# A change to a kernel

A Trainium2 kernel in raw Bass. Each change is traced through the code before it is run; then its result is given, and at the end why.

## The inputs

The reference program's inputs, by name, type and shape:

~~~text
x: float32 [8, 128, 128]
ctx_1024: float32 [8, 128, 128]
g_xattn: float32 [1]
g_ffn: float32 [1]
L0_xattn_Wq: float32 [128, 128]
L0_xattn_bq: float32 [128]
L0_xattn_Wk: float32 [128, 128]
L0_xattn_bk: float32 [128]
L0_xattn_Wv: float32 [128, 128]
L0_xattn_bv: float32 [128]
L0_xattn_Wo: float32 [128, 128]
L0_xattn_bo: float32 [128]
L0_ffn_gate_w: float32 [16, 128]
L0_ffn_gate_bias: float32 [16]
L0_ffn_w1: float32 [16, 96, 128]
L0_ffn_w2: float32 [16, 128, 96]
L0_ffn_w3: float32 [16, 96, 128]
L0_ffn_ws1: float32 [96, 128]
L0_ffn_ws2: float32 [128, 96]
L0_ffn_ws3: float32 [96, 128]
~~~

## The kernel

This version passes the check below. Parts that the changes do not touch are left out, as marked.

~~~python
from contextlib import ExitStack
import numpy as np
import concourse.bass as bass
from concourse import mybir
F32 = mybir.dt.float32
F32R = mybir.dt.float32r
BF16 = mybir.dt.bfloat16
ALU = mybir.AluOpType
ACT = mybir.ActivationFunctionType
AX_X = mybir.AxisListType.X
B, S, D = 8, 128, 128
H = 16
DK = D // H
NT = B * S
# ... lines 15 to 20 stand in the diff
TOP_G, TOP_E = 2, 4
SCALE = 2.5
EPS = 1e-5
PARTS = 3
SLOTS = {"q": (0, 0, 0, 1, 1, 2), "k": (0, 1, 2, 0, 1, 0)}
NS = len(SLOTS["q"])
KROWS = NS * DK
MROWS = KROWS + PARTS
NBLK = NE * NI // 128 + 1
SENT, MASKED, TAKEN = -3e38, -1e38, 3e38
def rows_of(k):
    return (NE * NI, NE * NI + NI) if k == 0 else ((k - 1) * 128, k * 128)
def flamingo(nc, x, k_pack, ctxT1, w_pack, vectors, w13T, w2T, out):
    with ExitStack() as stack:
        def sb(name, shape, dt=F32):
# ... lines 36 to 43 stand in the diff
        xb_sb = sb("xb_sb", [128, B, D])
        xn_sb = sb("xn_sb", [128, B, D])
# ... lines 46 to 52 stand in the diff
        gb_sb, gates = vec_sb[:, 2 * D:2 * D + NE], vec_sb[:, 2 * D + NE:2 * D + NE + 2]
        tg = sb("tg", [128, 2])
        w13_sb = sb("w13_sb", [128, 2, NE * NI + NI])
        w13hi = sb("w13hi", [128, 2, NE * NI + NI], F32R)
        w13lo = sb("w13lo", [128, 2, NE * NI + NI], F32R)
# ... lines 58 to 66 stand in the diff
        PT = sb("PT", [128, 2, H, S])
        negmax = sb("negmax", [128, 2, HP])
        maxrest = sb("maxrest", [128, 2, HP])
        maxpart = sb("maxpart", [128, 2, PARTS, HP], BF16)
        mT_sb = sb("mT_sb", [2 * PARTS * HP, 2, S], BF16)
        OA = sb("OA", [128, 4 * S])
        rden = sb("rden", [128, H])
        on_sb = sb("on_sb", [128, H, DK])
        onT = sb("onT", [128, S])
        stats = sb("stats", [128, B, 6])
        mv = sb("mv", [128, B, 2])
        lnv, rstd = sb("lnv", [128, B]), sb("rstd", [128, B])
        nt = sb("nt", [128, 3, B])
        x2T = sb("x2T", [128, HT])
        x2hi = [sb(f"x2hi{h}", [128, HT], F32R) for h in range(NHALF)]
        x2lo = [sb(f"x2lo{h}", [128, HT], F32R) for h in range(NHALF)]
        eneg = sb("eneg", [128, HB, NE])
        score = sb("score", [128, HB, NE])
# ... lines 85 to 90 left out
        masked = sb("masked", [128, HB, NE + TOP_E])
        top8 = sb("top8", [128, HB, 8])
        taken = sb("taken", [128, HB, NE + TOP_E])
        wsel = sb("wsel", [128, HB, NE])
        wsum = sb("wsum", [128, 3, HB])
        comb = sb("comb", [128, HB, NE])
        combrest = sb("combrest", [128, HB, NE])
        combpart = sb("combpart", [128, HB, PARTS, NE], BF16)
        combT = [sb(f"combT{h}", [PARTS * NE, HT], BF16) for h in range(NHALF)]
        sel = sb("sel", [PARTS * NE, NE, NI], BF16)
        hact = PT[:, 0, 0:12, :].rearrange("p (i c) q -> p i (c q)", i=3)
        silu = PT[:, 1, 0:8, :].rearrange("p (i c) q -> p i (c q)", i=2)
        su = PT[:, 1, 8:16, :].rearrange("p (i c) q -> p i (c q)", i=2)
# ... lines 104 to 114 stand in the diff
        pool_step, dve_step = sem("pool_step"), sem("dve_step")
# ... lines 116 to 123 stand in the diff
        s1_done, max_read = sem("s1_done"), sem("max_read")
        parts_done, mt_done, mt_copied = sem("parts_done"), sem("mt_done"), sem("mt_copied")
        m_in = [sem("m_in0"), sem("m_in1")]
        s2_done, exp_done, pv_done, oa_ready = (sem("s2_done"), sem("exp_done"), sem("pv_done"),
                                                sem("oa_ready"))
        ot_done, on_ready, onT_done, onT_ready = (sem("ot_done"), sem("on_ready"), sem("onT_done"),
                                                  sem("onT_ready"))
        wo_done, x2_done = sem("wo_done"), sem("x2_done")
        x2T_ps, x2T_copied, x2hi_ready, x2lo_ready = (sem("x2T_ps"), sem("x2T_copied"),
                                                      sem("x2hi_ready"), sem("x2lo_ready"))
        logit_done, eneg_ready, comb_ready = sem("logit_done"), sem("eneg_ready"), sem("comb_ready")
        combT_ps, combT_ready = sem("combT_ps"), sem("combT_ready")
        g_done, u_done, c_done = sem("g_done"), sem("u_done"), sem("c_done")
        silu_done, u_read, h_done = sem("silu_done"), sem("u_read"), sem("h_done")
        hhi_done, hlo_done, hy_done = sem("hhi_done"), sem("hlo_done"), sem("hy_done")
# ... lines 139 to 150 stand in the diff
            return s - s // NBLK
        def wait_u_read(eng, s):
            if s >= 0 and s % NBLK:
# ... lines 154 to 185 stand in the diff
                for ph in range(2):
                    n = PARTS * HP
                    sp.dma_start(QS[h][64 * ph + KROWS:64 * ph + MROWS, :, ts],
                                 mT_sb[n * ph:n * ph + n, b % 2, :]).then_inc(m_in[b % 2], 16)
            for h in range(NHALF):
                sp.wait_ge(out_ready, h + 1)
                sp.dma_start(out[HB * h:HB * h + HB].rearrange("b s d -> s b d"),
                             o_sb[:, HB * h:HB * h + HB, :]).then_inc(out_sent, 16)
            sp.wait_ge(out_sent, 16 * NHALF)
        @block.gpsimd
        def _(pool):
            steps = [0]
            def step(ins):
                steps[0] += 1
                ins.then_inc(pool_step, 1)
                pool.wait_ge(pool_step, steps[0])
            step(pool.memset(identF[:, :], 0.0))
            pool.affine_select(out=identF[:, :], in_=identF[:, :], compare_op=ALU.not_equal, fill=1.0,
                               base=0, pattern=[[-1, 128]], channel_multiplier=1).then_inc(ident_ready, 1)
            pool.memset(KS[1][:, :, :].bitcast(F32), ONES2).then_inc(kones, 1)
            pool.wait_ge(ident_ready, 1)
            pool.tensor_copy(identB[:, :], identF[:, :]).then_inc(bident_ready, 1)
            step(pool.memset(v_pad[:, :, :, :], 0.0))
            pool.memset(v_pad[:, :, :, DK:DK + 1], 1.0).then_inc(vpad_ready, 1)
            pool.memset(masked[:, :, NE:NE + TOP_E], SENT).then_inc(consts, 1)
# ... lines 211 to 214 left out
            pool.wait_ge(vec_in, 16)
            pool.wait_ge(tanh_ready, 1)
            step(pool.tensor_scalar(bo_sb, bo_sb, tg[:, 0:1], None, ALU.mult))
            pool.wait_ge(x0_in, 16)
            pool.wait_ge(x1_in, 16)
            pool.tensor_tensor(xb_sb[:, :, :], x_sb[:, :, :],
# ... lines 221 to 227 stand in the diff
            step(pool.memset(sel[:, :, :], 0.0))
            for p in range(PARTS):
                ins = pool.affine_select(out=sel[:, :, :], in_=sel[:, :, :], compare_op=ALU.not_equal,
                                         fill=1.0, base=-NE * p, pattern=[[-1, NE], [0, NI]],
                                         channel_multiplier=1)
                if p < PARTS - 1:
                    step(ins)
                else:
                    ins.then_inc(sel_ready, 1)
            pool.wait_ge(w2_in, 32)
            pool.tensor_copy(w2hi[0:NI, 0, :], w2_sb[0:NI, 0, :])
            step(pool.tensor_copy(w2hi[:, 1:NBLK, :], w2_sb[:, 1:NBLK, :]))
            pool.tensor_tensor(w2lo[0:NI, 0, :], w2_sb[0:NI, 0, :], w2hi[0:NI, 0, :].bitcast(F32),
                               ALU.subtract)
            pool.tensor_tensor(w2lo[:, 1:NBLK, :], w2_sb[:, 1:NBLK, :],
                               w2hi[:, 1:NBLK, :].bitcast(F32), ALU.subtract).then_inc(wsplit, 1)
            def low_x2(h):
                pool.wait_ge(x2T_copied, h + 1)
                pool.wait_ge(x2hi_ready, h + 1)
                pool.tensor_tensor(x2lo[h][:, :], x2T[:, :], x2hi[h][:, :].bitcast(F32),
                                   ALU.subtract).then_inc(x2lo_ready, 1)
            low_x2(0)
            for s in range(2 * NBLK):
                r = rows_of(s % NBLK)
# ... lines 252 to 255 left out
                pool.tensor_tensor(hlo[0:n, s % 3, :], hact[0:n, s % 3, :],
                                   hhi[0:n, s % 3, :].bitcast(F32), ALU.subtract).then_inc(hlo_done, 1)
                if s == X2T_AT + 1:
                    low_x2(1)
        @block.scalar
        def _(act):
# ... lines 262 to 298 stand in the diff
            def move_maxima(b):
                act.wait_ge(mt_done, b + 1)
                if b >= 2:
                    act.wait_ge(m_in[b % 2], 32 * (b // 2))
                act.activation(mT_sb[:, b % 2, :], mT_ps, ACT.Copy).then_inc(mt_copied, 1)
            def exponentials(b, c):
                act.wait_ge(s2_done, 2 * b + c + 1)
                if b >= 2 and c == 0:
                    act.wait_ge(pv_done, b - 1)
                act.activation(PT[:, b % 2, :, :].rearrange("k (p h) q -> k p h q", p=2)
                               [:, :, 4 * c:4 * c + 4, :].rearrange("k p h q -> k p (h q)"),
                               ps[:, S2B:S2B + 2, :], ACT.Exp, scale=DK ** -0.5).then_inc(exp_done, 1)
            def move_values(b):
# ... lines 312 to 314 left out
                act.activation(OA[:, :], bank(OB), ACT.Copy).then_inc(oa_ready, 1)
            def move_onT(b):
                act.wait_ge(onT_done, b + 1)
                if b:
                    act.wait_ge(wo_done, b)
                act.activation(onT[:, :], bank(OB, S), ACT.Copy).then_inc(onT_ready, 1)
            def move_x2T(h):
                act.wait_ge(x2T_ps, h + 1)
                act.activation(x2hi[h][:, :], bank(MB), ACT.Copy).then_inc(x2hi_ready, 1)
# ... lines 324 to 326 left out
                act.activation(x2T[:, :], bank(MB), ACT.Copy).then_inc(x2T_copied, 1)
            def sigmoid_exp(h):
                act.wait_ge(logit_done, h + 1)
                act.activation(eneg[:, :, :], ps[:, MB, 0:HB * NE].rearrange("p (t e) -> p t e", e=NE),
                               ACT.Exp, scale=-1.0).then_inc(eneg_ready, 1)
            def move_combT(h):
                act.wait_ge(combT_ps, h + 1)
                act.activation(combT[h][:, :], combT_bank, ACT.Copy).then_inc(combT_ready, 1)
            for i in range(B + 3):
                if 1 <= i <= B:
# ... lines 337 to 354 stand in the diff
                n = r[1] - r[0]
                act.wait_ge(g_done, s + 1)
                wait_u_read(act, s - 2)
                act.activation(silu[0:n, s % 2, :], ps[0:n, GB + s % 2, :],
                               ACT.Silu).then_inc(silu_done, 1)
            def high_h(s):
                r = rows_of(s % NBLK)
# ... lines 362 to 365 left out
                act.activation(hhi[0:n, s % 3, :], hact[0:n, s % 3, :], ACT.Copy).then_inc(hhi_done, 1)
            def move_yT(h):
                act.wait_ge(hy_done, NBLK * (h + 1))
                if h:
                    act.wait_ge(y_ps, h)
                act.activation(yT[:, :], bank(YB), ACT.Copy).then_inc(yT_ready, 1)
            for s in range(2 * NBLK):
# ... lines 373 to 383 left out
                if s == NBLK + DOWN_LAG:
                    move_yT(0)
            high_h(2 * NBLK - 1)
            move_yT(1)
        @block.vector
        def _(dve):
            steps = [0]
            def step(ins):
                steps[0] += 1
                ins.then_inc(dve_step, 1)
                dve.wait_ge(dve_step, steps[0])
            dve.memset(KS[0][:, :, :].bitcast(F32), ONES2).then_inc(kones, 1)
            def ln_stats(src, b):
                return dve.bn_stats(stats[:, b, :], src[:, b, :])
            def ln_variance(cols):
                for b in range(cols.start, cols.stop):
# ... lines 400 to 439 stand in the diff
            def ln_all_stats(cols):
                for b in range(cols.start, cols.stop):
                    ins = ln_stats(x_sb, b)
# ... lines 443 to 467 stand in the diff
                if b:
                    dve.wait_ge(mt_done, b)
                step(dve.tensor_copy(maxpart[:, :, 0, :], negmax[:, :, :]))
                step(dve.tensor_tensor(maxrest[:, :, :], negmax[:, :, :], maxpart[:, :, 0, :],
                                       ALU.subtract))
                step(dve.tensor_copy(maxpart[:, :, 1, :], maxrest[:, :, :]))
                dve.tensor_tensor(maxpart[:, :, 2, :], maxrest[:, :, :], maxpart[:, :, 1, :],
                                  ALU.subtract).then_inc(parts_done, 1)
            def normalize(b):
                o = bank(TB).rearrange("q (h r) -> q h r", r=32)
# ... lines 478 to 480 left out
                step(dve.reciprocal(rden[:, :], o[:, :, DK]))
                if b:
                    dve.wait_ge(onT_done, b)
                dve.tensor_tensor(on_sb[:, :, :], o[:, :, 0:DK],
                                  rden[:, :].unsqueeze(2).broadcast_to([128, H, DK]),
                                  ALU.mult).then_inc(on_ready, 1)
            def residual(b):
# ... lines 488 to 494 stand in the diff
            def route_scores(h):
                dve.wait_ge(eneg_ready, h + 1)
                step(dve.tensor_scalar(eneg[:, :, :], eneg[:, :, :], 1.0, None, ALU.add))
                step(dve.reciprocal(score[:, :, :], eneg[:, :, :]))
                step(dve.tensor_tensor(biased[:, :, :], score[:, :, :],
                                       gb_sb.unsqueeze(1).broadcast_to([128, HB, NE]), ALU.add))
# ... lines 501 to 508 left out
                step(dve.tensor_tensor(gtop[:, 4, :], gtop[:, 0, :], gtop[:, 3, :], ALU.add))
            def route_groups():
                gs = gtop[:, 4, :].rearrange("p (t g) -> p t g", g=NG)
                other = gs.unsqueeze(2).broadcast_to([128, HB, NG, NG])
# ... lines 513 to 528 left out
            def route_top():
                for t in range(HB):
                    ins = dve.max(top8[:, t, :], masked[:, t, :])
                step(ins)
                step(dve.memset(top8[:, :, TOP_E:8], SENT))
                for t in range(HB):
                    ins = dve.match_replace(taken[:, t, :], top8[:, t, :], masked[:, t, :], TAKEN)
                step(ins)
            def route_weights(h):
                step(dve.scalar_tensor_tensor(wsel[:, :, :], taken[:, :, 0:NE], TAKEN / 2,
                                              score[:, :, :], ALU.is_ge, ALU.mult))
                step(dve.tensor_reduce(wsum[:, 0, :], wsel[:, :, :], AX_X, ALU.add))
                step(dve.tensor_scalar(wsum[:, 1, :], wsum[:, 0, :], 1e-20, None, ALU.add))
                step(dve.reciprocal(wsum[:, 2, :], wsum[:, 1, :]))
                step(dve.scalar_tensor_tensor(comb[:, :, :], wsel[:, :, :], SCALE,
                                              wsum[:, 2, :].unsqueeze(2).broadcast_to([128, HB, NE]),
# ... lines 545 to 547 left out
                step(dve.tensor_copy(combpart[:, :, 0, :], comb[:, :, :]))
                step(dve.tensor_tensor(combrest[:, :, :], comb[:, :, :], combpart[:, :, 0, :],
                                       ALU.subtract))
# ... lines 551 to 572 stand in the diff
                    route_groups()
                if i == HB + 5:
# ... lines 575 to 581 stand in the diff
                n = r[1] - r[0]
                dve.wait_ge(silu_done, s + 1)
                dve.wait_ge(u_done, s + 1)
# ... lines 585 to 587 left out
                if k == 0:
                    dve.tensor_tensor(hact[0:n, s % 3, :], silu[0:n, s % 2, :], ps[0:n, UB + s % 2, :],
                                      ALU.mult).then_inc(h_done, 1)
                else:
                    if s >= 2:
                        dve.wait_ge(h_done, s - 1)
                    dve.tensor_tensor(su[:, s % 2, :], silu[:, s % 2, :], ps[:, UB + s % 2, :],
# ... lines 595 to 597 left out
                    dve.tensor_tensor(hact[:, s % 3, :], su[:, s % 2, :], ps[:, CB + s % 2, :],
                                      ALU.mult).then_inc(h_done, 1)
            def finish(h):
                dve.wait_ge(y_ps, h + 1)
                dve.scalar_tensor_tensor(o_sb[:, HB * h:HB * h + HB, :].rearrange("p b d -> p (b d)"),
                                         bank(MB), tg[:, 1:2],
                                         x2_sb[:, HB * h:HB * h + HB, :].rearrange("p b d -> p (b d)"),
                                         ALU.mult, ALU.add).then_inc(out_ready, 1)
            for s in range(2 * NBLK):
# ... lines 607 to 615 left out
                if s == NBLK + DOWN_LAG + 1:
                    finish(0)
            finish(1)
        @block.tensor
        def _(pe):
# ... lines 621 to 673 stand in the diff
                    pe.wait_ge(exp_done, n)
                for i in range(4):
                    for ph in range(2):
                        hp = 4 * c + i
                        rows = slice(64 * ph, 64 * ph + MROWS)
                        ins = matmul(ps[:, S2B + ph, i * S:(i + 1) * S], KS[h][rows, hp, ts],
                                     QS[h][rows, hp, ts])
                ins.then_inc(s2_done, 1)
            def transpose_maxima(b):
# ... lines 683 to 689 stand in the diff
                    pe.wait_ge(on_ready, b - 2)
                pe.transpose(mT_ps, maxpart[:, :, :, :].rearrange("q p r h -> q (p r h)"),
                             identB[:, :]).then_inc(mt_done, 1)
            def values(b):
                pe.wait_ge(exp_done, 2 * b + 2)
# ... lines 695 to 701 stand in the diff
                        ins = matmul(ps[32 * j:32 * j + 32, OB, g * S:(g + 1) * S],
                                     v_pad[:, b, head, :], PT[:, b % 2, head, :])
                ins.then_inc(pv_done, 1)
            def transpose_values(b):
                pe.wait_ge(oa_ready, b + 1)
                pe.wait_ge(mt_copied, min(b + 3, B))
                if b:
                    pe.wait_ge(on_ready, b)
                for g in range(4):
                    ins = pe.transpose(ps[:, TB, g * S:(g + 1) * S], OA[:, g * S:(g + 1) * S],
                                       identF[:, :])
                ins.then_inc(ot_done, 1)
            def transpose_normalized(b):
                pe.wait_ge(on_ready, b + 1)
                pe.transpose(bank(OB, S), on_sb[:, :, :].rearrange("q h d -> q (h d)"),
# ... lines 717 to 725 stand in the diff
                for b in range(HB * h, HB * h + HB):
                    pe.wait_ge(xn_ready, B + b + 1)
                    ins = pe.transpose(ps[:, MB, (b % HB) * S:(b % HB + 1) * S], xn_sb[:, b, :],
                                       identF[:, :])
                ins.then_inc(x2T_ps, 1)
            def logits(h):
                pe.wait_ge(x2T_copied, h + 1)
                pe.wait_ge(x2hi_ready, h + 1)
                for t in range(HB):
                    ins = matmul(ps[:, MB, t * NE:(t + 1) * NE], x2T[:, t * S:(t + 1) * S], gw_sb)
                ins.then_inc(logit_done, 1)
            def transpose_comb(h):
                pe.wait_ge(comb_ready, h + 1)
                for t in range(HB):
# ... lines 740 to 768 stand in the diff
                return matmul(o, wlo, hi, start=False, stop=stop)
            def up(s):
                h, k = divmod(s, NBLK)
                r = rows_of(k)
                n = r[1] - r[0]
                cols = slice(*r)
# ... lines 775 to 780 left out
                split_product(ps[0:n, GB + s % 2, :], w13hi[:, 0, cols], w13lo[:, 0, cols],
                              x2hi[h][:, :], x2lo[h][:, :]).then_inc(g_done, 1)
                wait_u_read(pe, s - 2)
                split_product(ps[0:n, UB + s % 2, :], w13hi[:, 1, cols], w13lo[:, 1, cols],
# ... lines 785 to 796 left out
            def down(s):
# ... lines 798 to 806 left out
                split_product(bank(YB), w2hi[0:n, k, :], w2lo[0:n, k, :], hhi[0:n, s % 3, :],
                              hlo[0:n, s % 3, :], start=(k == 0), stop=(k == NBLK - 1)).then_inc(hy_done, 1)
            def transpose_y(h):
# ... lines 810 to 812 left out
                for t in range(HB):
                    ins = pe.transpose(ps[:, MB, t * D:(t + 1) * D], yT[:, t * S:(t + 1) * S],
                                       identF[:, :])
                ins.then_inc(y_ps, 1)
            for s in range(2 * NBLK + DOWN_LAG):
                if s < 2 * NBLK:
# ... lines 819 to 825 left out
                if s == COMBT_AT:
                    transpose_comb(1)
                if s == NBLK + DOWN_LAG + 1:
# ... lines 829 to 834 stand in the diff
           L0_xattn_Wv, L0_xattn_bv, L0_xattn_Wo, L0_xattn_bo, L0_ffn_gate_w, L0_ffn_gate_bias,
           L0_ffn_w1, L0_ffn_w2, L0_ffn_w3, L0_ffn_ws1, L0_ffn_ws2, L0_ffn_ws3):
    import concourse.bacc as bacc
    from concourse.bass_utils import run_bass_kernel_spmd
    def column(a):
        return np.asarray(a).reshape(D, 1)
    def side_by_side(*arrays):
        return np.ascontiguousarray(np.concatenate([np.asarray(a) for a in arrays], -1))
    def features_first(w, shared):
        return np.concatenate([np.asarray(w).reshape(NE * NI, D), np.asarray(shared)], 0).T
    ctxT = np.asarray(ctx_1024).reshape(NT, D).T
    w2 = np.transpose(np.asarray(L0_ffn_w2), (0, 2, 1)).reshape(NE * NI, D)
    w1, w3 = features_first(L0_ffn_w1, L0_ffn_ws1), features_first(L0_ffn_w3, L0_ffn_ws3)
# ... lines 848 to 855 stand in the diff
        "w13T": np.ascontiguousarray(np.stack([w1, w3], 1)),
        "w2T": np.ascontiguousarray(np.concatenate([w2, np.asarray(L0_ffn_ws2).T], 0)),
    }
    nc = bacc.Bacc("TRN2", target_bir_lowering=False, num_devices=1)
    args = [nc.dram_tensor(f"in_{n}", a.shape, mybir.dt.from_np(a.dtype), kind="ExternalInput").ap()
            for n, a in arrays.items()]
    out = nc.dram_tensor("out", (B, S, D), F32, kind="ExternalOutput").ap()
# ... lines 863 to 865 left out
~~~

## The check

Each version is built for the chip and then run in the instruction-level simulator with its race detector on. The run must end, and the outputs must be finite and agree with the reference within bounds. A version can fail by a data race, a semaphore race, a deadlock, NaN or inf, wrong values, a read of memory that it has not written, or a refusal by the build. The simulator fills memory that was never written with NaN and refuses most reads of bytes that still belong to an earlier tile.

## Change 1, to the kernel above

~~~diff
--- before.py
+++ after.py
@@ -15,6 +15,9 @@
 NHALF = 2
 HB = B // NHALF
 HT = NT // NHALF
+QT = NT // 4
+NQ = NT // QT
+QB = QT // S
 HP = H // 2
 NE, NI, NG = 16, 96, 4
 EG = NE // NG
@@ -36,8 +39,8 @@
             return stack.enter_context(nc.sbuf_tensor(name, shape, dt))
         def sem(name):
             return stack.enter_context(nc.semaphore(name))
-        k_sb = sb("k_sb", [128, D + 2 + HT])
-        ctx1_sb = sb("ctx1_sb", [128, HT])
+        k_sb = sb("k_sb", [128, D + 2 + QT])
+        ctx1_sb = sb("ctx1_sb", [128, NT - QT])
         w_sb = sb("w_sb", [128, 3 * D + NE])
         vec_sb = sb("vec_sb", [128, 2 * D + NE + 2])
         x_sb = sb("x_sb", [128, B, D])
@@ -46,7 +49,6 @@
         xnT = sb("xnT", [128, NT])
         x2_sb = sb("x2_sb", [128, B, D])
         wk_sb, bk_sb, bq_sb = k_sb[:, 0:D], k_sb[:, D:D + 1], k_sb[:, D + 1:D + 2]
-        ctx_sb = [k_sb[:, D + 2:D + 2 + HT], ctx1_sb[:, :]]
         wq_sb, wv_sb, wo_sb = w_sb[:, 0:D], w_sb[:, D:2 * D], w_sb[:, 2 * D:3 * D]
         gw_sb = w_sb[:, 3 * D:3 * D + NE]
         bv_sb, bo_sb = vec_sb[:, 0:D], vec_sb[:, D:2 * D]
@@ -58,9 +60,8 @@
         w2_sb = sb("w2_sb", [128, NBLK, D])
         w2hi, w2lo = sb("w2hi", [128, NBLK, D], F32R), sb("w2lo", [128, NBLK, D], F32R)
         identF, identB = sb("identF", [128, 128]), sb("identB", [128, 128], BF16)
-        full = sb("full", [128, HT])
-        rest = sb("rest", [128, HT])
-        part = {"q": sb("qpart", [128, NS, HT], BF16), "k": sb("kpart", [128, NS, HT], BF16)}
+        rest = sb("rest", [128, 2, QT])
+        part = {"q": sb("qpart", [128, 2, NS, QT], BF16), "k": sb("kpart", [128, 2, NS, QT], BF16)}
         QS = [sb(f"QS{h}", [128, HP, HT], BF16) for h in range(NHALF)]
         KS = [sb(f"KS{h}", [128, HP, HT], BF16) for h in range(NHALF)]
         v_pad = sb("v_pad", [128, B, H, 32])
@@ -104,11 +105,12 @@
         hhi, hlo = sb("hhi", [128, 3, HT], F32R), sb("hlo", [128, 3, HT], F32R)
         yT = sb("yT", [128, HT])
         o_sb = xb_sb
-        scr = {t: [nc.dram_tensor(f"scr_{t}{h}", [H * DK, NS * HT], BF16, kind="Internal").ap()
-                   for h in range(NHALF)] for t in "qk"}
+        scr = {t: [nc.dram_tensor(f"scr_{t}{c}", [H * DK, NS * QT], BF16, kind="Internal").ap()
+                   for c in range(NQ)] for t in "qk"}
         ps = stack.enter_context(nc.psum_tensor("ps", [128, 8, 512], F32))
         x0_in, x1_in, kp_in, ctx1_in = sem("x0_in"), sem("x1_in"), sem("kp_in"), sem("ctx1_in")
-        w_in, vec_in, w13_in, w2_in = sem("w_in"), sem("vec_in"), sem("w13_in"), sem("w2_in")
+        w_in, vec_in, w1_in, w3_in, w2_in = (sem("w_in"), sem("vec_in"), sem("w1_in"), sem("w3_in"),
+                                             sem("w2_in"))
         ident_ready, bident_ready, consts = sem("ident_ready"), sem("bident_ready"), sem("consts")
         vpad_ready, kones = sem("vpad_ready"), sem("kones")
         xb_ready, sel_ready, wsplit = sem("xb_ready"), sem("sel_ready"), sem("wsplit")
@@ -116,8 +118,8 @@
         tanh_ready = sem("tanh_ready")
         kproj, qproj, vproj = sem("kproj"), sem("qproj"), sem("vproj")
         proj_moved, slots_ready = sem("proj_moved"), sem("slots_ready")
-        scr_out = {t: [sem(f"scr_out_{t}{h}") for h in range(NHALF)] for t in "qk"}
-        stacked = {t: [sem(f"stacked_{t}{h}") for h in range(NHALF)] for t in "qk"}
+        scr_out = {t: [sem(f"scr_out_{t}{c}") for c in range(NQ)] for t in "qk"}
+        stacked = {t: [sem(f"stacked_{t}{c}") for c in range(NQ)] for t in "qk"}
         var_ready, rstd_guess = sem("var_ready"), sem("rstd_guess")
         xn_ready, xnT_ps, xnT_ready = sem("xn_ready"), sem("xnT_ps"), sem("xnT_ready")
         v_ready = sem("v_ready")
@@ -139,12 +141,16 @@
         yT_ready, y_ps, out_ready, out_sent = (sem("yT_ready"), sem("y_ps"), sem("out_ready"),
                                                sem("out_sent"))
         block = stack.enter_context(nc.Block())
-        S1B, S2B, OB, TB, YB, MB = 0, 2, 4, 5, 6, 7
+        S1B, S2B, OB, TB, YB, MB = (0, 6), 2, 4, 5, 6, 7
         GB, UB, CB = 0, 2, 4
         mT_ps = ps[0:2 * PARTS * HP, TB, 0:S // 2].bitcast(BF16)
         combT_bank = ps[0:PARTS * NE, MB, 0:HT // 2].bitcast(BF16)
         def bank(n, cols=512):
             return ps[:, n, 0:cols]
+        def ctxT(first, n):
+            if first < QT:
+                return k_sb[:, D + 2 + first:D + 2 + first + n]
+            return ctx1_sb[:, first - QT:first - QT + n]
         def tok(b):
             return b // HB, slice((b % HB) * S, (b % HB + 1) * S)
         def routed(s):
@@ -154,32 +160,44 @@
                 eng.wait_ge(u_read, routed(s))
             elif s >= 0:
                 eng.wait_ge(h_done, s + 1)
-        PROJ = [("k", 0), ("q", 0), ("k", 1), ("q", 1)]
+        PROJ = [(t, c) for c in range(NQ) for t in "kq"]
+        PROJ_BANK = {("k", 0): 0, ("q", 0): 1, ("k", 1): 4, ("q", 1): 5, ("k", 2): 3, ("q", 2): 4}
+        def proj_ps(t, c):
+            cols = slice(QT * (c == 3), QT * (c == 3) + QT)
+            return ps[:, PROJ_BANK[t, min(c, 2)], cols]
+        def gather(eng, n):
+            t, c = PROJ[n]
+            dst = QS if t == "q" else KS
+            cols = slice(QT * (c % 2), QT * (c % 2) + QT)
+            eng.wait_ge(scr_out[t][c], 16)
+            if t == "k":
+                eng.wait_ge(kones, 2)
+            for ph in range(2):
+                src = scr[t][c][HP * DK * ph:HP * DK * (ph + 1), :]
+                eng.dma_start(dst[c // 2][64 * ph:64 * ph + KROWS, :, cols],
+                              src.rearrange("(h d) (s t) -> (d s) h t", d=DK, s=NS)
+                              ).then_inc(stacked[t][c], 16)
         @block.sync
         def _(sp):
-            sp.dma_start(x_sb[:, 0:HB, :], x[0:HB].rearrange("b s d -> s b d")).then_inc(x0_in, 16)
+            sp.dma_start(x_sb[:, 0:QB, :], x[0:QB].rearrange("b s d -> s b d")).then_inc(x0_in, 16)
             sp.dma_start(k_sb[:, :], k_pack).then_inc(kp_in, 16)
-            sp.dma_start(x_sb[:, HB:B, :], x[HB:B].rearrange("b s d -> s b d")).then_inc(x1_in, 16)
+            sp.dma_start(x_sb[:, QB:B, :], x[QB:B].rearrange("b s d -> s b d")).then_inc(x1_in, 16)
             sp.dma_start(ctx1_sb[:, :], ctxT1).then_inc(ctx1_in, 16)
             def spread(n):
-                t, h = PROJ[n]
+                t, c = PROJ[n]
                 sp.wait_ge(slots_ready, n + 1)
-                sp.dma_start(scr[t][h], part[t][:, :, :].rearrange("p s t -> p (s t)"))\
-                    .then_inc(scr_out[t][h], 16)
-            def gather(n):
-                t, h = PROJ[n]
-                dst = QS if t == "q" else KS
-                sp.wait_ge(scr_out[t][h], 16)
-                if t == "k":
-                    sp.wait_ge(kones, 2)
-                for ph in range(2):
-                    src = scr[t][h][HP * DK * ph:HP * DK * (ph + 1), :]
-                    sp.dma_start(dst[h][64 * ph:64 * ph + KROWS, :, :],
-                                 src.rearrange("(h d) (s t) -> (d s) h t", d=DK, s=NS)
-                                 ).then_inc(stacked[t][h], 16)
-            for n in range(len(PROJ)):
+                sp.dma_start(scr[t][c], part[t][:, c % 2, :, :].rearrange("p s t -> p (s t)"))\
+                    .then_inc(scr_out[t][c], 16)
+            spread(0)
+            spread(1)
+            gather(sp, 0)
+            spread(2)
+            gather(sp, 1)
+            spread(3)
+            gather(sp, 2)
+            gather(sp, 3)
+            for n in range(4, len(PROJ)):
                 spread(n)
-                gather(n)
             for b in range(B):
                 h, ts = tok(b)
                 sp.wait_ge(mt_copied, b + 1)
@@ -221,7 +239,7 @@
                                bo_sb.unsqueeze(1).broadcast_to([128, B, D]),
                                ALU.add).then_inc(xb_ready, 1)
             for i in range(2):
-                pool.wait_ge(w13_in, 16)
+                pool.wait_ge((w1_in, w3_in)[i], 16)
                 step(pool.tensor_copy(w13hi[:, i, :], w13_sb[:, i, :]))
                 pool.tensor_tensor(w13lo[:, i, :], w13_sb[:, i, :], w13hi[:, i, :].bitcast(F32),
                                    ALU.subtract).then_inc(wsplit, 1)
@@ -262,37 +280,39 @@
             act.dma_start(w_sb[:, :], w_pack).then_inc(w_in, 16)
             act.dma_start(vec_sb[:, :], vectors.partition_broadcast(128)).then_inc(vec_in, 16)
             act.preload_act_table_set("natural_log_exp_and_others")
-            def move_projection(n, bias, proj_done, count, bank_no):
-                t, h = PROJ[n]
-                act.wait_ge(proj_done, count)
-                if n:
-                    act.wait_ge(slots_ready, n)
-                act.activation(full[:, :], bank(bank_no), ACT.Identity, bias=bias)
-                if n >= 2:
-                    act.wait_ge(scr_out[t][0], 16)
-                act.activation(part[t][:, 0, :], bank(bank_no), ACT.Identity,
-                               bias=bias).then_inc(proj_moved, 1)
+            def first_part(n):
+                t, c = PROJ[n]
+                act.wait_ge(kproj if t == "k" else qproj, min(c, 2) + 1)
+                if c >= 2:
+                    act.wait_ge(scr_out[t][c - 2], 16)
+                if c == 3:
+                    act.wait_ge(slots_ready, n - 1)
+                act.activation(part[t][:, c % 2, 0, :], proj_ps(t, c), ACT.Identity,
+                               bias=bk_sb if t == "k" else bq_sb).then_inc(proj_moved, 1)
             def guess_rstd(n, cols):
                 act.wait_ge(var_ready, n + 1)
                 act.activation(lnv[:, cols], nt[:, 0, cols], ACT.Ln).then_inc(rstd_guess, 1)
                 act.wait_ge(rstd_guess, 2 * n + 1)
                 act.activation(rstd[:, cols], lnv[:, cols], ACT.Exp, scale=-0.5).then_inc(rstd_guess, 1)
-            def move_xnT(h):
-                act.wait_ge(xnT_ps, h + 1)
-                act.activation(xnT[:, HT * h:HT * h + HT], bank(2 + h), ACT.Copy).then_inc(xnT_ready, 1)
-            guess_rstd(0, slice(0, HB))
+            def move_xnT(n):
+                cols = XN_COLS[n]
+                act.wait_ge(xnT_ps, n + 1)
+                act.activation(xnT[:, cols], bank(2 + n % 2, cols.stop - cols.start),
+                               ACT.Copy).then_inc(xnT_ready, 1)
+            guess_rstd(0, slice(0, QB))
+            act.dma_start(w13_sb[:, 0, :], w13T[:, 0, :]).then_inc(w1_in, 16)
             act.wait_ge(kp_in, 16)
-            move_projection(0, bk_sb, kproj, 1, 0)
             move_xnT(0)
-            guess_rstd(1, slice(HB, B))
-            move_projection(1, bq_sb, qproj, 1, 4)
+            first_part(0)
+            guess_rstd(1, slice(QB, B))
+            first_part(1)
+            first_part(2)
             move_xnT(1)
-            move_projection(2, bk_sb, kproj, 2, 1)
-            move_projection(3, bq_sb, qproj, 2, 5)
-            act.dma_start(w13_sb[:, :, :], w13T).then_inc(w13_in, 16)
-            act.dma_start(w2_sb[:, 1:NBLK, :],
-                          w2T[0:NE * NI, :].rearrange("(k p) n -> p k n", p=128)).then_inc(w2_in, 16)
-            act.dma_start(w2_sb[0:NI, 0, :], w2T[NE * NI:NE * NI + NI, :]).then_inc(w2_in, 16)
+            first_part(3)
+            move_xnT(2)
+            for n in range(4, len(PROJ)):
+                first_part(n)
+            act.dma_start(w13_sb[:, 1, :], w13T[:, 1, :]).then_inc(w3_in, 16)
             act.wait_ge(vec_in, 16)
             act.activation(tg[:, :], gates, ACT.Tanh).then_inc(tanh_ready, 1)
             act.preload_act_table_set("natural_log_exp_and_others")
@@ -337,18 +357,24 @@
                     move_maxima(i - 1)
                 if i == HB + 3:
                     guess_rstd(2, slice(0, HB))
+                if 2 <= i < B + 2:
+                    exponentials(i - 2, 0)
                 if i >= 3:
                     move_values(i - 3)
                 if i == HB + 4:
                     move_x2T(0)
                 if 2 <= i < B + 2:
-                    exponentials(i - 2, 0)
+                    exponentials(i - 2, 1)
                 if i >= 3:
                     move_onT(i - 3)
-                if 2 <= i < B + 2:
-                    exponentials(i - 2, 1)
                 if i == HB + 4:
                     sigmoid_exp(0)
+                if i == 2:
+                    for n in range(4, len(PROJ)):
+                        gather(act, n)
+                    act.dma_start(w2_sb[:, 1:NBLK, :], w2T[0:NE * NI, :]
+                                  .rearrange("(k p) n -> p k n", p=128)).then_inc(w2_in, 16)
+                    act.dma_start(w2_sb[0:NI, 0, :], w2T[NE * NI:NE * NI + NI, :]).then_inc(w2_in, 16)
             guess_rstd(3, slice(HB, B))
             def silus(s):
                 r = rows_of(s % NBLK)
@@ -400,40 +426,41 @@
                     ins = dve.bn_aggr(mv[:, b, :], stats[:, b, :])
                 step(ins)
                 dve.tensor_scalar(nt[:, 0, cols], mv[:, cols, 1], EPS, None, ALU.add).then_inc(var_ready, 1)
-            def ln_apply(n, src, cols):
+            def ln_refine(n, cols):
                 dve.wait_ge(rstd_guess, 2 * n + 2)
                 step(dve.tensor_tensor(nt[:, 1, cols], rstd[:, cols], rstd[:, cols], ALU.mult))
                 step(dve.scalar_tensor_tensor(nt[:, 2, cols], nt[:, 1, cols], -0.5, nt[:, 0, cols],
                                               ALU.mult, ALU.mult))
                 step(dve.scalar_tensor_tensor(nt[:, 1, cols], nt[:, 2, cols], 1.5, rstd[:, cols],
                                               ALU.add, ALU.mult))
+            def ln_apply(src, cols):
                 for b in range(cols.start, cols.stop):
                     dve.tensor_scalar(xn_sb[:, b, :], src[:, b, :], mv[:, b, 0:1], nt[:, 1, b:b + 1],
                                       ALU.subtract, ALU.mult).then_inc(xn_ready, 1)
             def split(n):
-                t, h = PROJ[n]
-                p = part[t]
+                t, c = PROJ[n]
+                p, left = part[t][:, c % 2, :, :], rest[:, n % 2, :]
                 dve.wait_ge(proj_moved, n + 1)
-                if n:
-                    dve.wait_ge(slots_ready, n)
+                if n >= 2:
+                    dve.wait_ge(slots_ready, n - 1)
+                step(dve.scalar_tensor_tensor(left, proj_ps(t, c), bk_sb if t == "k" else bq_sb,
+                                              p[:, 0, :], ALU.add, ALU.subtract))
                 if t == "q":
-                    step(dve.tensor_tensor(rest[:, :], full[:, :], p[:, 0, :], ALU.subtract))
-                    dve.tensor_copy(p[:, 1:3, :], p[:, 0:1, :].broadcast_to([128, 2, HT]))
-                    step(dve.tensor_copy(p[:, 3, :], rest[:, :]))
+                    step(dve.tensor_copy(p[:, 3, :], left))
+                    dve.tensor_copy(p[:, 1:3, :], p[:, 0:1, :].broadcast_to([128, 2, QT]))
                     dve.tensor_copy(p[:, 4, :], p[:, 3, :])
-                    last = dve.tensor_tensor(p[:, 5, :], rest[:, :], p[:, 3, :], ALU.subtract)
+                    last = dve.tensor_tensor(p[:, 5, :], left, p[:, 3, :], ALU.subtract)
                 else:
-                    step(dve.tensor_tensor(rest[:, :], full[:, :], p[:, 0, :], ALU.subtract))
-                    step(dve.tensor_copy(p[:, 1, :], rest[:, :]))
+                    step(dve.tensor_copy(p[:, 1, :], left))
                     dve.tensor_copy(p[:, 3:5, :], p[:, 0:2, :])
                     dve.tensor_copy(p[:, 5, :], p[:, 0, :])
-                    last = dve.tensor_tensor(p[:, 2, :], rest[:, :], p[:, 1, :], ALU.subtract)
+                    last = dve.tensor_tensor(p[:, 2, :], left, p[:, 1, :], ALU.subtract)
                 last.then_inc(slots_ready, 1)
             def move_v(n):
                 dve.wait_ge(vproj, n + 1)
                 dve.tensor_tensor(
                     v_pad[:, HB * n:HB * n + HB, :, 0:DK],
-                    bank(6 + n).rearrange("p (b h d) -> p b h d", b=HB, d=DK),
+                    bank(OB).rearrange("p (b h d) -> p b h d", b=HB, d=DK),
                     bv_sb.rearrange("p (h d) -> p h d", d=DK).unsqueeze(1)
                     .broadcast_to([128, HB, H, DK]), ALU.add).then_inc(v_ready, 1)
             lo4, hi4 = slice(0, HB), slice(HB, B)
@@ -443,25 +470,26 @@
                 step(ins)
                 ln_variance(cols)
             dve.wait_ge(x0_in, 16)
-            ln_all_stats(lo4)
+            ln_all_stats(slice(0, QB))
+            ln_refine(0, slice(0, QB))
+            ln_apply(x_sb, slice(0, QB))
             dve.wait_ge(x1_in, 16)
-            ln_all_stats(hi4)
-            ln_apply(0, x_sb, lo4)
+            ln_all_stats(slice(QB, B))
+            dve.wait_ge(kp_in, 16)
             split(0)
-            ln_apply(1, x_sb, hi4)
+            ln_refine(1, slice(QB, B))
+            ln_apply(x_sb, slice(QB, 2 * QB))
             split(1)
             split(2)
-            dve.wait_ge(vec_in, 16)
-            dve.wait_ge(vpad_ready, 1)
-            move_v(0)
-            split(3)
-            move_v(1)
+            ln_apply(x_sb, slice(2 * QB, B))
+            for n in range(3, len(PROJ)):
+                split(n)
             def maxima(b, c):
                 dve.wait_ge(s1_done, 2 * b + c + 1)
                 if b and c == 0:
                     dve.wait_ge(parts_done, b)
                 dve.tensor_reduce(negmax[:, :, 4 * c:4 * c + 4],
-                                  ps[:, S1B:S1B + 2, :].rearrange("q p (h k) -> q p h k", k=S),
+                                  ps[:, S1B[c]:S1B[c] + 2, :].rearrange("q p (h k) -> q p h k", k=S),
                                   AX_X, ALU.max, negate=True).then_inc(max_read, 1)
             def maxima_parts(b):
                 dve.wait_ge(max_read, 2 * b + 2)
@@ -488,7 +516,7 @@
                 dve.wait_ge(wo_done, b + 1)
                 if b == 0:
                     dve.wait_ge(xb_ready, 1)
-                dve.scalar_tensor_tensor(x2_sb[:, b, :], bank(YB, D), tg[:, 0:1], xb_sb[:, b, :],
+                dve.scalar_tensor_tensor(x2_sb[:, b, :], ps[:, OB, S:S + D], tg[:, 0:1], xb_sb[:, b, :],
                                          ALU.mult, ALU.add).then_inc(x2_done, 1)
                 dve.wait_ge(x2_done, b + 1)
                 step(ln_stats(x2_sb, b))
@@ -551,22 +579,28 @@
                 step(dve.tensor_copy(combpart[:, :, 1, :], combrest[:, :, :]))
                 dve.tensor_tensor(combpart[:, :, 2, :], combrest[:, :, :], combpart[:, :, 1, :],
                                   ALU.subtract).then_inc(comb_ready, 1)
-            for i in range(B + 3):
+            for i in range(B + 4):
                 if i < B:
                     maxima(i, 0)
+                if i == 0:
+                    dve.wait_ge(vec_in, 16)
+                    dve.wait_ge(vpad_ready, 1)
+                if i < 2:
+                    move_v(i)
+                if i >= 4:
+                    residual(i - 4)
+                if i == HB + 3:
+                    ln_variance(lo4)
                 if i < B:
                     maxima(i, 1)
-                if i >= 3:
+                if i == HB + 3:
+                    ln_refine(2, lo4)
+                    dve.wait_ge(xnT_ps, len(XN_COLS))
+                    ln_apply(x2_sb, lo4)
+                if 3 <= i < B + 3:
                     normalize(i - 3)
                 if i < B:
                     maxima_parts(i)
-                if i >= 3:
-                    residual(i - 3)
-                if i == HB + 2:
-                    ln_variance(lo4)
-                if i == HB + 3:
-                    dve.wait_ge(xnT_ps, NHALF)
-                    ln_apply(2, x2_sb, lo4)
                 if i == HB + 4:
                     dve.wait_ge(consts, 2)
                     route_scores(0)
@@ -575,7 +609,8 @@
                     route_top()
                     route_weights(0)
             ln_variance(hi4)
-            ln_apply(3, x2_sb, hi4)
+            ln_refine(3, hi4)
+            ln_apply(x2_sb, hi4)
             def ffn_step(s):
                 k = s % NBLK
                 r = rows_of(k)
@@ -621,53 +656,67 @@
             def matmul(o, lhsT, rhs, start=True, stop=True):
                 return pe.matmul(o, lhsT, rhs, start=start, stop=stop)
             def project_v(n):
+                if n:
+                    pe.wait_ge(v_ready, n)
+                else:
+                    pe.wait_ge(slots_ready, len(PROJ))
                 for b in range(HB * n, HB * n + HB):
-                    ins = matmul(ps[:, 6 + n, (b % HB) * D:(b % HB + 1) * D],
-                                 ctx_sb[n][:, (b % HB) * S:(b % HB + 1) * S], wv_sb)
+                    ins = matmul(ps[:, OB, (b % HB) * D:(b % HB + 1) * D], ctxT(b * S, S), wv_sb)
                 ins.then_inc(vproj, 1)
-            def transpose_xn(h):
-                for b in range(HB * h, HB * h + HB):
+            def transpose_xn(n):
+                cols = XN_COLS[n]
+                if n == 2:
+                    pe.wait_ge(xnT_ready, 1)
+                for b in range(cols.start // S, cols.stop // S):
                     pe.wait_ge(xn_ready, b + 1)
-                    ins = pe.transpose(ps[:, 2 + h, (b % HB) * S:(b % HB + 1) * S], xn_sb[:, b, :],
-                                       identF[:, :])
+                    at = b * S - cols.start
+                    ins = pe.transpose(ps[:, 2 + n % 2, at:at + S], xn_sb[:, b, :], identF[:, :])
                 ins.then_inc(xnT_ps, 1)
-            def project_q(h):
-                pe.wait_ge(xnT_ready, h + 1)
-                matmul(bank(4 + h), wq_sb, xnT[:, HT * h:HT * h + HT]).then_inc(qproj, 1)
+            def project_k(n):
+                cols = XN_COLS[n]
+                if n == 1:
+                    pe.wait_ge(ctx1_in, 16)
+                if n == 2:
+                    pe.wait_ge(xnT_ready, 2)
+                matmul(bank(PROJ_BANK["k", n], cols.stop - cols.start), wk_sb,
+                       ctxT(cols.start, cols.stop - cols.start)).then_inc(kproj, 1)
+            def project_q(n):
+                cols = XN_COLS[n]
+                pe.wait_ge(xnT_ready, n + 1)
+                if n == 2:
+                    pe.wait_ge(slots_ready, 3)
+                matmul(bank(PROJ_BANK["q", n], cols.stop - cols.start), wq_sb,
+                       xnT[:, cols]).then_inc(qproj, 1)
             pe.wait_ge(kp_in, 16)
-            matmul(bank(0), wk_sb, ctx_sb[0]).then_inc(kproj, 1)
+            project_k(0)
             pe.wait_ge(ident_ready, 1)
             pe.wait_ge(w_in, 16)
             transpose_xn(0)
             project_q(0)
-            pe.wait_ge(ctx1_in, 16)
-            matmul(bank(1), wk_sb, ctx_sb[1]).then_inc(kproj, 1)
+            project_k(1)
             transpose_xn(1)
             project_q(1)
-            project_v(0)
-            project_v(1)
+            transpose_xn(2)
+            project_k(2)
+            project_q(2)
             def scores(b, c):
                 n = 2 * b + c
                 h, ts = tok(b)
-                if n == 0:
-                    pe.wait_ge(proj_moved, 3)
-                if n == 0 or n == 2 * HB:
-                    pe.wait_ge(stacked["k"][h], 32)
-                    pe.wait_ge(stacked["q"][h], 32)
-                if n:
-                    pe.wait_ge(max_read, n)
+                if c == 0 and b % QB == 0:
+                    pe.wait_ge(stacked["k"][b // QB], 32)
+                    pe.wait_ge(stacked["q"][b // QB], 32)
+                if n >= 2:
+                    pe.wait_ge(max_read, n - 1)
                 for i in range(4):
                     for ph in range(2):
                         hp = 4 * c + i
                         rows = slice(64 * ph, 64 * ph + KROWS)
-                        ins = matmul(ps[:, S1B + ph, i * S:(i + 1) * S], QS[h][rows, hp, ts],
+                        ins = matmul(ps[:, S1B[c] + ph, i * S:(i + 1) * S], QS[h][rows, hp, ts],
                                      KS[h][rows, hp, ts])
                 ins.then_inc(s1_done, 1)
             def scores_less_max(b, c):
                 n = 2 * b + c
                 h, ts = tok(b)
-                if n == 0:
-                    pe.wait_ge(xnT_ready, 2)
                 if c == 0:
                     pe.wait_ge(m_in[b % 2], 32 * (b // 2 + 1))
                 if n:
@@ -683,7 +732,6 @@
                 pe.wait_ge(parts_done, b + 1)
                 if b == 0:
                     pe.wait_ge(bident_ready, 1)
-                    pe.wait_ge(proj_moved, 4)
                 else:
                     pe.wait_ge(mt_copied, b)
                 if b >= 3:
@@ -695,7 +743,7 @@
                 if b == 0:
                     pe.wait_ge(v_ready, 2)
                 else:
-                    pe.wait_ge(onT_ready, b)
+                    pe.wait_ge(x2_done, b)
                 for g in range(4):
                     for j in range(4):
                         head = 4 * g + j
@@ -717,9 +765,7 @@
                              identF[:, :]).then_inc(onT_done, 1)
             def project_out(b):
                 pe.wait_ge(onT_ready, b + 1)
-                if b:
-                    pe.wait_ge(x2_done, b)
-                matmul(bank(YB, D), onT[:, :], wo_sb).then_inc(wo_done, 1)
+                matmul(ps[:, OB, S:S + D], onT[:, :], wo_sb).then_inc(wo_done, 1)
             def transpose_x2(h):
                 if h:
                     pe.wait_ge(combT_ready, h)
@@ -740,29 +786,31 @@
                     ins = pe.transpose(combT_bank[:, t * S:(t + 1) * S],
                                        combpart[:, t, :, :].rearrange("p r e -> p (r e)"), identB[:, :])
                 ins.then_inc(combT_ps, 1)
-            for i in range(B + 3):
+            for i in range(B + 4):
                 if i < B:
                     scores(i, 0)
+                if i < 2:
+                    project_v(i)
+                if i >= 4:
+                    project_out(i - 4)
                 if 1 <= i <= B:
                     transpose_maxima(i - 1)
-                if i >= 3:
+                if 2 <= i < B + 2:
+                    scores_less_max(i - 2, 0)
+                if 3 <= i < B + 3:
                     values(i - 3)
                 if i < B:
                     scores(i, 1)
                 if i == HB + 4:
                     transpose_x2(0)
-                if i >= 3:
+                if 3 <= i < B + 3:
                     transpose_values(i - 3)
                 if 2 <= i < B + 2:
-                    scores_less_max(i - 2, 0)
-                if i >= 3:
+                    scores_less_max(i - 2, 1)
+                if 3 <= i < B + 3:
                     transpose_normalized(i - 3)
                 if i == HB + 4:
                     logits(0)
-                if 2 <= i < B + 2:
-                    scores_less_max(i - 2, 1)
-                if i >= 3:
-                    project_out(i - 3)
             def split_product(o, whi, wlo, hi, lo, start=True, stop=True):
                 matmul(o, whi, hi, start=start, stop=False)
                 matmul(o, whi, lo, start=False, stop=False)
@@ -829,6 +877,7 @@
                     transpose_y(0)
             transpose_y(1)
 ONES2 = float(np.array([0x3F803F80], np.uint32).view(np.float32)[0])
+XN_COLS = (slice(0, QT), slice(QT, 2 * QT), slice(2 * QT, NT))
 DOWN_LAG = 3
 X2T_AT, LOGITS_AT, COMBT_AT = 0, 2, 7
 def kernel(x, ctx_1024, g_xattn, g_ffn, L0_xattn_Wq, L0_xattn_bq, L0_xattn_Wk, L0_xattn_bk,
@@ -848,8 +897,8 @@
     arrays = {
         "x": np.ascontiguousarray(x),
         "k_pack": side_by_side(np.asarray(L0_xattn_Wk).T, column(L0_xattn_bk), column(L0_xattn_bq),
-                               ctxT[:, 0:HT]),
-        "ctxT1": side_by_side(ctxT[:, HT:NT]),
+                               ctxT[:, 0:QT]),
+        "ctxT1": side_by_side(ctxT[:, QT:NT]),
         "w_pack": side_by_side(np.asarray(L0_xattn_Wq).T, np.asarray(L0_xattn_Wv).T,
                                np.asarray(L0_xattn_Wo).T, np.asarray(L0_ffn_gate_w).T),
         "vectors": side_by_side(L0_xattn_bv, L0_xattn_bo, L0_ffn_gate_bias, g_xattn, g_ffn),
~~~

### Trace

1. Diff, in order.
- QT=256, NQ=4, QB=2.
- k_sb and ctx1_sb widths move; `full` goes; `rest` and `part` become two-deep.
- scr, scr_out and stacked go per quarter; w13_in splits into w1_in and w3_in.
- S1B becomes (0,6); ctxT, PROJ_BANK and proj_ps are new; gather now takes the engine and goes per quarter.
- SP interleaves spread and gather.
- ACT gets first_part and three move_xnT; exponentials are reordered; gathers 4..7 and the w2 loads move to i==2.
- DVE: ln_refine/ln_apply separate, split reads PSUM, move_v uses OB, residual reads `ps[:, OB, S:S+D]` one trip later.
- PE: new project_k/q/v, scores waits and loop order, B+4 trips; two waits leave.
- Host packs are recut.

2. Shapes. `ctxT(256,256)` is ctx1_sb[:,0:256]; `ctxT(512,512)` is 256:768, the end of NT-QT=768. The host gives ctxT[:,0:256] and the rest, so tokens match. `part` takes 2·6·256·2 = 6144 bytes, as 6·512·2 did. Dropping `full` frees 2048 bytes and the other SBUF sizes balance. In gather, d steps 6·256 and s steps 256, so (d s) is 48 uniform rows, which equals KROWS. Closed.

3. Startup banks. PE writes k0→0, xn(0)→2, q0→1, k1→4, xn(1)→3, q1→5, xn(2)→2, k2→3, q2→4. Is bank 2 free for xn(2)? `if n == 2: pe.wait_ge(xnT_ready, 1)` means move_xnT(0) has read it. k2 into bank 3 waits xnT_ready 2, so move_xnT(1) is done. q2 into bank 4 waits slots_ready 3, so first_part(2) and split(2) have both read k1. Each overwrite is covered.

4. Can ACT and DVE read one bank together? c=2 and c=3 share bank 3 (k) and bank 4 (q). split(4) reads bank 3 while first_part(6) wants it; `act.wait_ge(slots_ready, n - 1)` is 5, so split(4) has finished. n=7 waits for 6, so split(5) has finished. Each split waits proj_moved n+1, after ACT's own read. The Trainium skill says that even two reads of one bank collide; these waits separate them.

5. The new split instruction takes proj_ps from PSUM, the [128,1] bias from k_sb and p[:,0] from SBUF: one PSUM tensor input, which VectorE may take. The bias is covered by the added `dve.wait_ge(kp_in, 16)`. (proj+bias)-part0 is the old remainder. rest slot n%2: split(2) waits slots_ready 1, so split(0) is done. part reuse: n=4 waits scr_out["k"][0], n=7 scr_out["q"][1]; DVE's writes follow through proj_moved. The final increments follow the unsignalled copies on the strict-FIFO VectorE queue.

6. Does startup cycle? DVE normalises batches 0-1, does stats for 2-7 (var_ready 2), then waits proj_moved 1. ACT reaches first_part(0) after move_xnT(0), which needs xn_ready 2. guess_rstd(1) finds var_ready 2. first_part(2) needs k1, which PE issues before xn(1). move_xnT(1) needs xn_ready 4, given before split(1). xn(2) needs xn_ready 8, given after split(2), whose proj_moved 3 precedes move_xnT(1). SP issues spread(0..3) before gathers that need them, then spread(4..7). first_part(6) needs spread(2). No loop.

7. Gathers on ACT at i==2 need scr_out from SP's spreads, already reachable. Scores for b=4 and 6 wait stacked[2] and [3] at 32; b=0 and 2 use [0] and [1]. ACT's trip 2 needs only scores_less_max of batch 0, so PE is not held by batch 4. Destinations are cols 0:256 or 256:512 of one half, with kones awaited before K rows. The maximum rows 48:51 are disjoint.

8. Scores. n=2 waits max_read 1, n=3 waits 2, n=15 waits 14: each is the previous use of the same bank pair. The first trip to banks 0,1 follows stacked, hence slots_ready 2; banks 6,7 had no earlier user. The removed proj_moved waits for bank 5 are covered by project_v's `slots_ready` 8, earlier on PE. The removed xnT_ready 2 wait for bank 2 is covered by project_q(2)'s xnT_ready 3, and bank 3 by slots_ready 8.

9. Bank 4 now carries v, values, onT and the output projection. project_v(0) waits slots_ready 8; project_v(1) waits v_ready 1; values(0) waits v_ready 2. Middle trip i=5: project_out(1) waits onT_ready 2, writes columns 128:256; residual(1) reads them and raises x2_done 2; values(2) waits x2_done 2. move_values(2) raises oa_ready, transpose_values waits it, transpose_normalized then writes columns 0:128. No engine overlaps another there.

10. Does trip i deadlock? DVE residual(i-4) comes after maxima(i,0); PE issues scores(i,0) and project_out(i-4) first. values(i-3) precedes scores(i,1), so maxima(i,1) follows. exponentials(i-2,0) needs scores_less_max(i-2,0), issued before values; exponentials(i-2,1) follows move_values(i-3), whose values precede scores_less_max(i-2,1). At i=0, move_v(0) sits between the maxima as project_v(0) sits between the scores. Closed.

11. Layer norm at i=7: residual(3), ln_variance raises var_ready 3, ACT guesses, ln_refine(2) waits rstd_guess 6. `xnT_ps` is 3 by then. transpose_x2(0) writes bank 7 at i=8; was maxima(7,1) still reading? xn_ready 12 comes from ln_apply, queued after maxima(7,1) on VectorE, so no. logits(0) and route_scores(0) at i=8 follow in the same direction on all queues.

12. Tail. residual(7) at DVE i=11 reads bank 4 while PE enters up(0). up(0)'s products use banks 0 and 2 and, as the shared block, ffn_step reads no CB; up(1)'s CB is 5, already normalised (on_ready 8). up(2) would use bank 4: `wait_u_read(pe, s - 2)` gives h_done 1, and ffn_step(0) comes after residual(7) on DVE. Some of up's lines are left out, but that printed wait precedes the UB product. Bank 0 was released through parts_done 8.

13. w1_in and w3_in each reach 16 and the pool waits both; w2_in reaches 32 from two loads at i==2. XN_COLS is at module level. Left-out lines might use removed names; nothing printed does.

14. The riskiest new access is the projection in bank 4 beside values, closed by `pe.wait_ge(x2_done, b)` and onT_ready. No fault was found, so the forecast is that the check is met.

Verdict before the run: it passes the check (chance of passing: 88 in 100).

### Result

The version passed the check.

## Why change 1 passed

A near version failed with a semaphore race:

~~~text
SemaphoreRace: Pool (I-140) waits for semaphore $106 w13_in >= 16, which can be met by Activation (I-256) (incremented it to 16) and also by Activation (I-290) (incremented it to 32): on hardware the wait may pass after either.
~~~

From that version to this one:

~~~diff
--- before.py
+++ after.py
@@ -110,5 +110,6 @@
         ps = stack.enter_context(nc.psum_tensor("ps", [128, 8, 512], F32))
         x0_in, x1_in, kp_in, ctx1_in = sem("x0_in"), sem("x1_in"), sem("kp_in"), sem("ctx1_in")
-        w_in, vec_in, w13_in, w2_in = sem("w_in"), sem("vec_in"), sem("w13_in"), sem("w2_in")
+        w_in, vec_in, w1_in, w3_in, w2_in = (sem("w_in"), sem("vec_in"), sem("w1_in"), sem("w3_in"),
+                                             sem("w2_in"))
         ident_ready, bident_ready, consts = sem("ident_ready"), sem("bident_ready"), sem("consts")
         vpad_ready, kones = sem("vpad_ready"), sem("kones")
@@ -239,5 +240,5 @@
                                ALU.add).then_inc(xb_ready, 1)
             for i in range(2):
-                pool.wait_ge(w13_in, 16 * (i + 1))
+                pool.wait_ge((w1_in, w3_in)[i], 16)
                 step(pool.tensor_copy(w13hi[:, i, :], w13_sb[:, i, :]))
                 pool.tensor_tensor(w13lo[:, i, :], w13_sb[:, i, :], w13hi[:, i, :].bitcast(F32),
@@ -300,5 +301,5 @@
                                ACT.Copy).then_inc(xnT_ready, 1)
             guess_rstd(0, slice(0, QB))
-            act.dma_start(w13_sb[:, 0, :], w13T[:, 0, :]).then_inc(w13_in, 16)
+            act.dma_start(w13_sb[:, 0, :], w13T[:, 0, :]).then_inc(w1_in, 16)
             act.wait_ge(kp_in, 16)
             move_xnT(0)
@@ -312,5 +313,5 @@
             for n in range(4, len(PROJ)):
                 first_part(n)
-            act.dma_start(w13_sb[:, 1, :], w13T[:, 1, :]).then_inc(w13_in, 16)
+            act.dma_start(w13_sb[:, 1, :], w13T[:, 1, :]).then_inc(w3_in, 16)
             act.wait_ge(vec_in, 16)
             act.activation(tg[:, :], gates, ACT.Tanh).then_inc(tanh_ready, 1)
~~~

The easiest place to break was the split of the w13 load. Two DMAs from the Activation queue now fill `w13_sb[:, 0, :]` and `w13_sb[:, 1, :]` at different times, and Pool reads each half separately. The passing version gives each load its own semaphore, and Pool waits `pool.wait_ge((w1_in, w3_in)[i], 16)`. Each semaphore has one 16-increment, so 16 can only mean that load has landed.

The near version put both increments on `w13_in` and waited `16 * (i + 1)`. Its message names the first Pool wait, `w13_in >= 16`, which Activation I-256 or I-290 could meet. No printed line makes the second DMA wait for the first one's completion, nor for Pool's wait. The deciding rule, that two increments with no order between them must not both be able to meet one wait, comes from the message. The Trainium skill's DMA page gives the chip's reason: completion is not FIFO per issuing engine, and two DMAs in flight on one semaphore can fill the count before the first has fully landed. In the kernel before the change one load raised `w13_in` once, so its 16 was unambiguous.

The other new risk, bank 4 shared by values, onT and the output projection, is held by `pe.wait_ge(x2_done, b)` and the `onT_ready` waits.

The trace in hindsight. The forecast was right. Step 13 decided the tied point, "w1_in and w3_in each reach 16 and the pool waits both", but did not say why two semaphores are needed; step 14 ranked bank 4 as riskiest instead. Step 1's "two waits leave" is short: `proj_moved, 3` leaves `scores`, `proj_moved, 4` leaves `transpose_maxima`, `xnT_ready, 2` leaves `scores_less_max`, and `x2_done` moves from `project_out` to `values`, where it replaces `onT_ready, b`. Step 8 is false in giving both removed `proj_moved` waits to bank 5: the one in `scores` stood before the writes to banks 0 and 1, which the `stacked` waits now cover. Step 7's "needs only scores_less_max of batch 0" leaves out `move_maxima(1)`, whose `mt_done` PE raises earlier in the same trip, so its conclusion stands. Step 12's "up(2) would use bank 4" holds, since by the indexing printed in `ffn_step` its CB bank is `CB + s % 2` = 4. Its "`wait_u_read(pe, s - 2)` gives h_done 1" holds too, but that wait is printed before the UB product, and the lines with the CB product are left out. Step 12 thus rests on queue order and left-out lines of `up`. The pass settles that doubt for the simulator; the chip was not run.

To carry over. When one DMA load is split in two that can be in flight together, check that each has its own semaphore or that the second waits for the first's completion or for the wait that counts it, before trusting a wait on a partial count.
